# A change to a kernel

A Trainium2 kernel in Tile. Each change is traced through the code before it is run; then its result is given, and at the end why.

## The inputs

From the reference program:

~~~python
kernel_name = 'mk_seq_postln_d1_jaxref_r2_72dee5'
_drawn_inputs = setup_inputs
def setup_inputs(seed: int=0):
    np.random.seed(seed)
    _w = jnp.asarray
    def _L0_attn_setup():
        import jax, jax.numpy as jnp
        import numpy as np
        D_MODEL = 512
        NUM_HEADS = 16
        B, S = (1, 2048)
        key = jax.random.key(seed)
        kx, kq, kk, kv, ko = jax.random.split(key, 5)
        std = (1.0 / D_MODEL) ** 0.5
        def trunc(k):
            return std * jax.random.truncated_normal(k, -3.0, 3.0, (D_MODEL, D_MODEL), dtype=jnp.float32)
        return {'x': jax.random.normal(kx, (B, S, D_MODEL), dtype=jnp.float32), 'W_Q': trunc(kq), 'W_K': trunc(kk), 'W_V': trunc(kv), 'W_O': trunc(ko)}
    _L0_attn_in = _L0_attn_setup()
    def _L0_ffn_setup():
        import jax, jax.numpy as jnp
        import numpy as np
        B, S, D, E = (2, 1024, 512, 8)
        key = jax.random.key(seed)
        ks = jax.random.split(key, 5)
        x = jax.random.normal(ks[0], (B, S, D), dtype=jnp.float32)
        router_w = jax.random.normal(ks[1], (E, D), dtype=jnp.float32) * 0.02
        router_b = jnp.zeros((E,), dtype=jnp.float32)
        expert_w = jax.random.normal(ks[2], (E, D, D), dtype=jnp.float32) * 0.02
        expert_b = jnp.zeros((E, D), dtype=jnp.float32)
        return {'x': x, 'router_w': router_w, 'router_b': router_b, 'expert_w': expert_w, 'expert_b': expert_b}
    _L0_ffn_in = _L0_ffn_setup()
    _d = {'L0_attn_x': _L0_attn_in['x'], 'L0_attn_W_Q': _L0_attn_in['W_Q'], 'L0_attn_W_K': _L0_attn_in['W_K'], 'L0_attn_W_V': _L0_attn_in['W_V'], 'L0_attn_W_O': _L0_attn_in['W_O'], 'L0_ffn_router_w': _L0_ffn_in['router_w'], 'L0_ffn_router_b': _L0_ffn_in['router_b'], 'L0_ffn_expert_w': _L0_ffn_in['expert_w'], 'L0_ffn_expert_b': _L0_ffn_in['expert_b']}
    _x0 = _d['L0_attn_x']
    _d['L0_attn_x'] = jax.random.normal(jax.random.fold_in(jax.random.key(seed), 1), (8, 1024, 512), dtype=_x0.dtype)
    del _x0
    return _d
def setup_inputs(seed=0):
    import zlib
    import numpy as np
    out = dict(_drawn_inputs(seed))
    spreads = {'L0_ffn_router_b': (0.0, 0.1), 'L0_ffn_expert_b': (0.0, 0.347)}
    factors = {}
    for name, (base, spread) in spreads.items():
        noise = np.random.default_rng([zlib.crc32(name.encode()), seed]).standard_normal(out[name].shape)
        drawn = base * np.exp(spread * noise) if base else spread * noise
        out[name] = jnp.asarray(drawn.astype(out[name].dtype))
    for name, factor in factors.items():
        out[name] = (out[name] * factor).astype(out[name].dtype)
    return out
~~~

## The kernel

This version passes the check below.

~~~python
import math
from contextlib import ExitStack
import concourse.bass as bass
import concourse.tile as tile
from concourse import mybir
from concourse._compat import with_exitstack
from concourse.masks import make_identity
F32 = mybir.dt.float32
BF16 = mybir.dt.bfloat16
I32 = mybir.dt.int32
AF = mybir.ActivationFunctionType
ALU = mybir.AluOpType
AX = mybir.AxisListType
PSUM = bass.MemoryType.PSUM
DRAM = bass.MemoryType.DRAM
P = 128
HD = 32
LATE = 2
EPS = 1e-5
MASKED = -1e30
@with_exitstack
def attn_moe_kernel(ctx: ExitStack, tc: tile.TileContext, x, xT, wqT, wkT, wvT, woT, rwT, rb, ewT, eb, out):
    nc = tc.nc
    B, S, D = x.shape
    E = rwT.shape[1]
    NH = D // HD
    NK = D // P
    HG = P // HD
    NQT = S // P
    TT = B * NQT
    T0 = TT - LATE * NQT
    EARLY = -(-(T0 * P - E * (P - 1)) // P)
    LEFT = T0 - EARLY
    T1 = LATE * NQT + LEFT
    TOKS = (T0, T1)
    NTILE = (EARLY, (T1 * P + E * (P - 1)) // P)
    SLOTS = (T0, NTILE[1])
    NTOK = B * S
    scale = 1.0 / math.sqrt(HD)
    const = ctx.enter_context(tc.tile_pool(name="const", bufs=1))
    dram = ctx.enter_context(tc.tile_pool(name="dram", bufs=1, space=DRAM))
    ps_m = ctx.enter_context(tc.tile_pool(name="ps_m", bufs=4, space=PSUM))
    ps_f = ctx.enter_context(tc.tile_pool(name="ps_f", bufs=1, space=PSUM))
    ps_s = ctx.enter_context(tc.tile_pool(name="ps_s", bufs=1, space=PSUM))
    def bank(name, pool=ps_m):
        return pool.tile([P, 512], F32, tag="bank", name=name)
    ident = const.tile([P, P], F32, name="ident")
    make_identity(nc, ident)
    ident_b = const.tile([P, P], BF16, name="ident_b")
    make_identity(nc, ident_b)
    before = const.tile([P, P], F32, name="before")
    nc.gpsimd.memset(before, 1.0)
    nc.gpsimd.affine_select(
        out=before, in_=before, compare_op=ALU.is_gt, fill=0.0, base=0,
        pattern=[[1, P]], channel_multiplier=-1,
    )
    ones = const.tile([P, P], F32, name="ones")
    nc.gpsimd.memset(ones, 1.0)
    eps = const.tile([P, 1], F32, name="eps")
    nc.gpsimd.memset(eps, EPS)
    rev_i = const.tile([P, E], I32, name="rev_i")
    nc.gpsimd.iota(rev_i, pattern=[[-1, E]], base=E, channel_multiplier=0)
    rev = const.tile([P, E], F32, name="rev")
    nc.vector.tensor_copy(rev, rev_i)
    first_i = const.tile([P, max(NTILE)], I32, name="first_i")
    nc.gpsimd.iota(first_i, pattern=[[P, max(NTILE)]], base=0, channel_multiplier=0)
    first = const.tile([P, max(NTILE)], F32, name="first")
    nc.vector.tensor_copy(first, first_i)
    count_i = const.tile([P, P], I32, name="count_i")
    nc.gpsimd.iota(count_i, pattern=[[1, P]], base=0, channel_multiplier=0)
    count_b = const.tile([P, P], BF16, name="count_b")
    nc.vector.tensor_copy(count_b, count_i)
    nc.gpsimd.iota(count_i[:, 0:1], pattern=[[0, 1]], base=0, channel_multiplier=1)
    own_p = const.tile([P, 1], F32, name="own_p")
    nc.vector.tensor_copy(own_p, count_i[:, 0:1])
    rw_sb = const.tile([P, NK, E], F32, name="rw_sb")
    nc.scalar.dma_start(out=rw_sb, in_=rwT.rearrange("(k p) e -> p k e", p=P))
    rb_sb = const.tile([P, E], F32, name="rb_sb")
    nc.scalar.dma_start(out=rb_sb, in_=rb.to_broadcast([P, E]))
    logits = const.tile([P, TT, E], F32, name="logits")
    big = const.tile([P, E, NK, D], F32, name="big")
    x1 = dram.tile([NTOK, D], F32, name="x1")
    route_p = ctx.enter_context(tc.tile_pool(name="route", bufs=1))
    FIELDS = 6
    rec = [None] * 2
    weight = [None] * 2
    gat = [None] * 2
    sca = [None] * 2
    exp_of = [None] * 2
    def tile3(name, shape, dt=F32):
        return route_p.tile(shape, dt, tag=name, name=name)
    def route(s):
        v = {}
        nt, own = TOKS[s], (T0, LATE * NQT)[s]
        sh, sho, sht = [P, nt, E], [P, own, E], [P, NTILE[s], E]
        lg = logits[:, s * T0 : s * T0 + own, :]
        at = lambda name: tile3(name, [P, T0, E])[:, :nt, :]
        values = tile3(f"r_values{s}", [P, nt, FIELDS], BF16)
        GROUP = 4
        eng = nc.vector if s else nc.gpsimd
        def weights():
            v["top"] = top = tile3("r_top", [P, T0])[:, :own]
            nc.vector.tensor_reduce(top, lg, AX.X, ALU.max)
            v["pr"] = pr = at("r_a")[:, :own]
            nc.vector.tensor_tensor(pr, lg, top.unsqueeze(2).to_broadcast(sho), ALU.subtract)
            nc.scalar.activation(pr, pr, AF.Exp)
        def records_of_tokens():
            top, pr = v["top"], v["pr"]
            den = tile3("r_den", [P, T0])[:, :own]
            nc.vector.tensor_reduce(den, pr, AX.X, ALU.add)
            nc.vector.reciprocal(den, den)
            nc.vector.tensor_tensor(pr, pr, den.unsqueeze(2).to_broadcast(sho), ALU.mult)
            nc.vector.tensor_reduce(top, pr, AX.X, ALU.max)
            nc.vector.tensor_scalar_add(values[:, :own, 0], count_b[:, s * T0 : s * T0 + own], 1.0)
            nc.vector.tensor_copy(values[:, :own, 1], own_p.to_broadcast([P, own]))
            part = tile3("r_part", [P, T0])[:, :own]
            nc.vector.tensor_copy(part, top)
            for i in range(3):
                nc.vector.tensor_copy(values[:, :own, 3 + i], part)
                if i < 2:
                    nc.vector.tensor_tensor(part, part, values[:, :own, 3 + i], ALU.subtract)
            if s:
                nc.vector.tensor_copy(
                    values[:, own:, :], rec[0][:, :, EARLY:].rearrange("p f t -> p t f")
                )
        def expert_of_token():
            top, pr = v["top"], v["pr"]
            oh = at("r_b")[:, :own]
            nc.vector.tensor_tensor(oh, pr, top.unsqueeze(2).to_broadcast(sho), ALU.is_equal)
            nc.vector.tensor_tensor(oh, oh, rev.unsqueeze(1).to_broadcast(sho), ALU.mult)
            nc.vector.tensor_reduce(values[:, :own, 2], oh, AX.X, ALU.max)
        def one_hot():
            v["hot"] = hot = at("r_hot")
            nc.vector.tensor_tensor(
                hot, rev.unsqueeze(1).to_broadcast(sh), values[:, :, 2].unsqueeze(2).to_broadcast(sh),
                ALU.is_equal,
            )
        def count(name, which, ps):
            n = nt * E
            nc.tensor.matmul(
                ps[:, :n], lhsT=which, rhs=v["hot"].rearrange("p t e -> p (t e)"), start=True, stop=True
            )
            v[name] = at(f"r_{name}")
            return lambda: nc.vector.tensor_copy(v[name].rearrange("p t e -> p (t e)"), ps[:, :n])
        def running_sum(step, src, dst):
            src, dst = v[src], at(dst)
            nc.vector.tensor_copy(dst[:, :step, :], src[:, :step, :])
            nc.vector.tensor_tensor(dst[:, step:, :], src[:, step:, :], src[:, : nt - step, :], ALU.add)
            v["src"] = dst
        steps, src = [], "each"
        for i in range(math.ceil(math.log2(nt))):
            steps.append(lambda step=2**i, src=src, dst=("r_a", "r_b")[i % 2]: running_sum(step, src, dst))
            src = "src"
        def less(name, a):
            b = tile3(name, [P, E])
            nc.vector.memset(b[:, 0:1], 0.0)
            nc.vector.tensor_copy(b[:, 1:], a[:, : E - 1])
            return b
        def sum_up(a):
            for e in range(1, E):
                nc.vector.tensor_tensor(a[:, e : e + 1], a[:, e : e + 1], a[:, e - 1 : e], ALU.add)
        def ends():
            cnt_i = tile3("r_cnt_i", [P, E], I32)
            nc.vector.tensor_scalar_add(cnt_i, v["src"][:, nt - 1, :], float(P - 1 if s else 0))
            nc.vector.tensor_scalar(
                cnt_i, cnt_i, 7, 7, ALU.logical_shift_right, ALU.logical_shift_left
            )
            v["end"] = end = tile3(f"r_end{s}", [P, E])
            nc.vector.tensor_copy(end, cnt_i)
            sum_up(end)
            if not s:
                nc.vector.tensor_scalar_min(end, end, float(EARLY * P))
            v["base"] = less("r_base", end)
        def left_over():
            v["full"] = full = tile3("r_full", [P, E])
            nc.vector.tensor_tensor(full, v["end"], v["base"], ALU.subtract)
            past = tile3("r_past", [P, E])
            nc.vector.tensor_tensor(past, v["src"][:, nt - 1, :], full, ALU.subtract)
            sum_up(past)
            v["skip"] = skip = less("r_skip", past)
            nc.vector.tensor_tensor(skip, skip, v["end"], ALU.subtract)
            nc.vector.tensor_scalar_add(skip, skip, float(EARLY * P))
        def place():
            pos = v["src"]
            nc.vector.tensor_tensor(pos, pos, v["each"], ALU.subtract)
            nc.vector.tensor_tensor(pos, pos, v["rank"], ALU.add)
        def place_left_over():
            pos, over = v["src"], v["each"]
            nc.vector.tensor_tensor(over, pos, v["full"].unsqueeze(1).to_broadcast(sh), ALU.is_ge)
            nc.vector.tensor_tensor(over, over, v["skip"].unsqueeze(1).to_broadcast(sh), ALU.mult)
            nc.vector.tensor_tensor(pos, pos, over, ALU.add)
        def slot_of_each():
            pos = v["src"]
            nc.vector.tensor_tensor(pos, pos, v["base"].unsqueeze(1).to_broadcast(sh), ALU.add)
            nc.vector.tensor_tensor(pos, pos, v["hot"], ALU.mult)
            slot = tile3("r_slot", [P, T0])[:, :nt]
            nc.vector.tensor_reduce(slot, pos, AX.X, ALU.add)
            both = tile3("r_both", [P, 2, T0], I32)[:, :, :nt]
            nc.vector.tensor_copy(both[:, 1], slot)
            nc.vector.tensor_scalar(both[:, 0], both[:, 1], 7, None, ALU.logical_shift_right)
            nc.vector.tensor_scalar(both[:, 1], both[:, 1], P - 1, None, ALU.bitwise_and)
            v["at"] = at_b = tile3("r_at", [P, 2, T0], BF16)[:, :, :nt]
            nc.vector.tensor_copy(at_b, both)
        def places(t0):
            n = min(GROUP, nt - t0)
            shp, sht = [P, n, P], [P, n, SLOTS[s]]
            name = ("r_a", "r_b")[t0 // GROUP % 2]
            v["in_tile"] = in_tile = tile3(name, [P, GROUP, P], BF16)[:, :n]
            nc.vector.tensor_tensor(
                in_tile, count_b.unsqueeze(1).to_broadcast(shp),
                v["at"][:, 1, t0 : t0 + n].unsqueeze(2).to_broadcast(shp), ALU.is_equal,
            )
            v["tile"] = tile = tile3("r_hot", [P, GROUP, max(SLOTS)], BF16)[:, :n, : SLOTS[s]]
            nc.vector.tensor_tensor(
                tile, count_b[:, : SLOTS[s]].unsqueeze(1).to_broadcast(sht),
                v["at"][:, 0, t0 : t0 + n].unsqueeze(2).to_broadcast(sht), ALU.is_equal,
            )
        def filled(t0):
            n = min(GROUP, nt - t0)
            sh = [P, FIELDS, SLOTS[s]]
            v["fill"] = fill = []
            for i in range(n):
                if i % 2 == 0:
                    pair = tile3(("r_rank", "r_each")[i // 2], [P, 2, FIELDS, max(SLOTS)], BF16)
                fill.append(pair[:, i % 2, :, : SLOTS[s]])
                eng.tensor_tensor(
                    fill[i], v["tile"][:, i].unsqueeze(1).to_broadcast(sh),
                    values[:, t0 + i].unsqueeze(2).to_broadcast(sh), ALU.mult,
                )
        def to_slots(t0, ps):
            n, in_tile = min(GROUP, nt - t0), v["in_tile"]
            ps = ps[:, : FIELDS * SLOTS[s]].rearrange("p (f j) -> p f j", f=FIELDS)
            for i in range(n):
                nc.tensor.matmul(
                    ps, lhsT=in_tile[:, i], rhs=v["fill"][i], start=(i == 0), stop=(i == n - 1)
                )
            def out():
                if t0 == 0:
                    rec[s] = tile3(f"r_rec{s}", [P, FIELDS, SLOTS[s]])
                    nc.vector.tensor_copy(rec[s], ps)
                else:
                    nc.vector.tensor_tensor(rec[s], rec[s], ps, ALU.add)
                if t0 + GROUP < nt:
                    places(t0 + GROUP)
            return out
        def experts_of_tiles():
            past = tile3("r_b", [P, max(NTILE), E])[:, : NTILE[s]]
            nc.vector.tensor_tensor(
                past, first[:, : NTILE[s]].unsqueeze(2).to_broadcast(sht),
                v["end"].unsqueeze(1).to_broadcast(sht), ALU.is_ge,
            )
            ex = tile3("r_ex", [P, max(NTILE)])[:, : NTILE[s]]
            nc.vector.tensor_reduce(ex, past, AX.X, ALU.add)
            exp_of[s] = tile3(f"r_ex_i{s}", [P, NTILE[s]], I32)
            nc.vector.tensor_scalar_min(exp_of[s], ex, float(E - 1))
        def rows():
            n = NTILE[s]
            r = rec[s][:, :, :n]
            weight[s] = tile3(f"r_weight{s}", [P, n])
            nc.vector.tensor_tensor(weight[s], r[:, 3], r[:, 4], ALU.add)
            nc.vector.tensor_tensor(weight[s], weight[s], r[:, 5], ALU.add)
            row, none = tile3("r_row", [P, max(NTILE)])[:, :n], tile3("r_none", [P, max(NTILE)])[:, :n]
            nc.vector.tensor_scalar(row, r[:, 0], -1.0, float(P), ALU.add, ALU.mult)
            nc.vector.tensor_tensor(row, row, r[:, 1], ALU.add)
            nc.vector.tensor_scalar(none, r[:, 0], 0.0, float(NTOK + P), ALU.is_equal, ALU.mult)
            nc.vector.tensor_tensor(row, row, none, ALU.add)
            sca[s] = tile3(f"r_sca{s}", [P, n], I32)
            nc.vector.tensor_copy(sca[s], row)
            gat[s] = tile3(f"r_gat{s}", [P, n], I32)
            nc.vector.tensor_scalar_min(gat[s], row, float(NTOK - 1))
        def wait():
            pass
        def on_bank(f):
            f.bank = True
            return f
        head = [weights, wait, records_of_tokens, expert_of_token, one_hot]
        head += [on_bank(lambda ps: count("rank", before, ps)), on_bank(lambda ps: count("each", ones, ps))]
        then = steps + [ends] + ([] if s else [left_over]) + [place] + ([] if s else [place_left_over])
        then += [slot_of_each, experts_of_tiles]
        if s:
            then = [lambda fs=then[i : i + 2]: [f() for f in fs] for i in range(0, len(then), 2)]
        for t0 in range(0, nt, GROUP):
            if t0:
                then.append(on_bank(lambda ps, t=t0: to_slots(t - GROUP, ps)))
            else:
                then.append(lambda: places(0))
            then.append(lambda t=t0: filled(t))
        return head + then + [on_bank(lambda ps: to_slots((nt - 1) // GROUP * GROUP, ps)), rows]
    AHEAD = 5
    class experts:
        def __init__(self, raw):
            self.raw = raw
            self.got, self.turned, self.y, self.normed = {}, {}, {}, {}
            self.todo = [(s, j) for s in range(2) for j in range(NTILE[s])]
        def prepare(self, st):
            pool = lambda name, bufs: st.enter_context(tc.tile_pool(name=name, bufs=bufs))
            self.fp, bp = pool("ffn", 4), pool("bias", 1)
            self.bias = bp.tile([P, E, D], F32, name="bias")
            nc.sync.dma_start(out=self.bias.rearrange("p e o -> p (e o)"), in_=eb.to_broadcast([P, E * D]))
        def step(self, i):
            todo = self.todo
            self.fetch(i + AHEAD)
            if i + 1 < len(todo):
                self.turn(*todo[i + 1])
            if i < len(todo):
                self.times(*todo[i])
            if i:
                self.store(*todo[i - 1])
            if i < len(todo):
                self.norm(*todo[i])
        def fetch(self, i):
            if i >= len(self.todo):
                return
            s, j = self.todo[i]
            if i % 2 == 0:
                self.pair = self.raw.tile([P, 2, D], F32, tag="raw", name=f"g_{s}_{j}")
            g = self.pair[:, i % 2]
            nc.gpsimd.indirect_dma_start(
                out=g,
                out_offset=None,
                in_=x1[: NTOK if s else T0 * P, :],
                in_offset=bass.IndirectOffsetOnAxis(ap=gat[s][:, j : j + 1], axis=0),
                bounds_check=(NTOK if s else T0 * P) - 1,
                oob_is_err=True,
            )
            e = nc.values_load(
                exp_of[s][0:1, j : j + 1],
                engines=[mybir.EngineType.PE, mybir.EngineType.DVE],
                min_val=0,
                max_val=E - 1,
                skip_runtime_bounds_check_because="a count of at most E, cut to E - 1",
            )
            self.got[s, j] = g, e
        def turn(self, s, j):
            g, _ = self.got[s, j]
            t_ps = bank(f"gT_ps_{s}_{j}")
            for k in range(NK):
                nc.tensor.transpose(t_ps[:, k * P : (k + 1) * P], g[:, k * P : (k + 1) * P], ident)
            gT = self.fp.tile([P, NK, P], F32, tag="gT", name=f"gT_{s}_{j}")
            nc.scalar.copy(gT.rearrange("p k t -> p (k t)"), t_ps)
            self.turned[s, j] = gT
        def times(self, s, j):
            _, e = self.got[s, j]
            gT = self.turned.pop((s, j))
            self.y[s, j] = y_ps = bank(f"y_{s}_{j}")
            for k in range(NK):
                nc.tensor.matmul(
                    y_ps, lhsT=gT[:, k, :],
                    rhs=big[:, bass.ds(e, 1), k, :].rearrange("p a o -> p (a o)"),
                    start=(k == 0), stop=(k == NK - 1),
                )
        def norm(self, s, j):
            (h, e), y_ps = self.got.pop((s, j)), self.y.pop((s, j))
            t = self.fp.tile([P, D], F32, tag="t", name=f"yt_{s}_{j}")
            nc.vector.tensor_tensor(
                t, y_ps, self.bias[:, bass.ds(e, 1), :].rearrange("p a o -> p (a o)"), ALU.add
            )
            nc.vector.scalar_tensor_tensor(h, t, weight[s][:, j : j + 1], h, ALU.mult, ALU.add)
            stats = self.fp.tile([P, 6], F32, tag="stats", name=f"ystats_{s}_{j}")
            nc.vector.bn_stats(stats, h)
            mv = self.fp.tile([P, 2], F32, tag="mv", name=f"ymv_{s}_{j}")
            nc.vector.bn_aggr(mv, stats)
            rstd = self.fp.tile([P, 1], F32, tag="rstd", name=f"yrstd_{s}_{j}")
            nc.scalar.activation(rstd, mv[:, 1:2], AF.Sqrt, bias=eps)
            self.normed[s, j] = h, mv, rstd
        def store(self, s, j):
            h, mv, rstd = self.normed.pop((s, j))
            nc.vector.reciprocal(rstd, rstd)
            nc.vector.tensor_scalar(mv[:, 0:1], mv[:, 0:1], -1.0, rstd, ALU.mult, ALU.mult)
            nc.scalar.activation(h, h, AF.Identity, bias=mv[:, 0:1], scale=rstd)
            nc.gpsimd.indirect_dma_start(
                out=out,
                out_offset=bass.IndirectOffsetOnAxis(ap=sca[s][:, j : j + 1], axis=0),
                in_=h,
                in_offset=None,
                bounds_check=NTOK - 1,
                oob_is_err=False,
            )
    def attention():
        with ExitStack() as st:
            pool = lambda name, bufs: st.enter_context(tc.tile_pool(name=name, bufs=bufs))
            wp, hp, cp, work, small = pool("w", 1), pool("h", 5), pool("ctx", 1), pool("work", 2), pool("small", 4)
            NRAW = 7
            raw = pool("raw", NRAW)
            st2 = ExitStack()
            pool2 = lambda name, bufs: st2.enter_context(tc.tile_pool(name=name, bufs=bufs))
            vp, prob = pool2("v", 1), pool2("prob", 2)
            NG = NH // HG
            NC = S // 512
            NP = B * NG
            HALF = NQT // 2
            w_sb = {name: big[:, i] for i, name in enumerate(("wq", "wk", "wv"))}
            w_sb["wo"] = wp.tile([P, NK, D], F32, name="wo")
            ewT_todo = list(range(E))
            def load_expert(i):
                ewT_todo.remove(i)
                nc.sync.dma_start(out=big[:, i], in_=ewT[i].rearrange("(k p) o -> p k o", p=P))
            ones_b = const.tile([P, P], BF16, name="ones_b")
            nc.gpsimd.memset(ones_b, 1.0)
            wide_mask = const.tile([P, 640], BF16, name="wide_mask")
            nc.gpsimd.memset(wide_mask, 0.0)
            nc.gpsimd.affine_select(
                out=wide_mask[:, 512:], in_=wide_mask[:, 512:], compare_op=ALU.is_ge, fill=-MASKED,
                base=0, pattern=[[-1, P]], channel_multiplier=1,
            )
            parts = const.tile([P, NQT, HG, HD], BF16, name="parts")
            nc.gpsimd.memset(parts, 0.0)
            rwx = const.tile([P, NK, HD], F32, name="rwx")
            nc.gpsimd.memset(rwx, 0.0)
            rwc = const.tile([P, NK, HD], F32, name="rwc")
            nc.gpsimd.memset(rwc, 0.0)
            power = const.tile([P, HALF], F32, name="power")
            nc.gpsimd.memset(power, -0.5)
            xT_sb, Q, K, V, H, MV, ctxT, mT = {}, {}, {}, {}, {}, {}, {}, {}
            def load_w(name, w, k0=0, k1=NK):
                nc.sync.dma_start(
                    out=w_sb[name][:, k0:k1], in_=w.rearrange("(k p) o -> p k o", p=P)[:, k0:k1]
                )
            def load_x(b, c, k0=0, k1=NK):
                xT_sb[b, c] = big[:, 3 + c]
                nc.sync.dma_start(
                    out=xT_sb[b, c][:, k0:k1],
                    in_=xT[b].rearrange("(k p) s -> p k s", p=P)[:, k0:k1, c * 512 : c * 512 + 512],
                )
            def project(mm, out, rest=None, ks=range(NK)):
                def made(ps):
                    for k in ks:
                        for m in range(0, P, HD):
                            mm(ps[m : m + HD, :], k, slice(m, m + HD), k == ks[0], k == ks[-1])
                    return (lambda: out(ps)), rest
                return made
            def in_halves(project_it, *args):
                return [project_it(*args, ks=range(k, k + NK // 2)) for k in (0, NK // 2)]
            def run(made, name):
                out, rest = made(bank(name, ps_f))
                out()
                if rest:
                    rest()
            def project_qk(n, c, name):
                b, g = divmod(n, NG)
                dst = Q if name == "wq" else K
                if c == 0:
                    at = 2 * (name == "wk")
                    dst[n] = big[:, 5 + n % 3, at : at + 2, :].rearrange("p k t -> p (k t)")
                cols = slice(c * 512, c * 512 + 512)
                def mm(ps, k, m, start, stop):
                    nc.tensor.matmul(
                        ps, lhsT=w_sb[name][:, k, g * P : (g + 1) * P][:, m], rhs=xT_sb[b, c][:, k, :],
                        start=start, stop=stop,
                    )
                def out(ps):
                    if name == "wq":
                        nc.vector.tensor_scalar_mul(dst[n][:, cols], ps, -scale)
                    else:
                        nc.vector.tensor_copy(dst[n][:, cols], ps)
                return project(mm, out)
            v_free = list(range(NQT + HALF))
            v_slot = {}
            def project_v(b, i, ks=range(NK)):
                c, o = divmod(i * P, 512)
                def out(ps):
                    if ks[0] == 0:
                        v_slot[b, i] = v_free.pop(0)
                        V[b, i] = vp.tile([P, D], F32, tag=f"V{v_slot[b, i]}", name=f"V_{b}_{i}")
                        nc.vector.tensor_copy(V[b, i], ps)
                    else:
                        nc.vector.tensor_tensor(V[b, i], ps, V[b, i], ALU.add)
                return project(
                    lambda ps, k, m, start, stop: nc.tensor.matmul(
                        ps, lhsT=xT_sb[b, c][:, k, o : o + P][:, m], rhs=w_sb["wv"][:, k, :],
                        start=start, stop=stop,
                    ),
                    out, ks=ks,
                )
            def part(qt, c0, c1, at=0, to=0):
                return qt, c0, c1, at, to + c0
            m_units = [[part(7, 0, 512)], [part(7, 512, 1024)]]
            m_units += [[part(6, 0, 512)], [part(6, 512, 896), part(0, 0, 128, 384, 896)]]
            m_units += [[part(5, 0, 512)], [part(5, 512, 768), part(1, 0, 256, 256, 768)]]
            m_units += [[part(4, 0, 512)], [part(4, 512, 640), part(2, 0, 384, 128, 640)]]
            m_units += [[part(3, 0, 512)]]
            assert S == 1024 and sum(c1 - c0 for us in m_units for _, c0, c1, _, _ in us) == P * 36
            NU = len(m_units)
            low, lowA, sums, raws = {}, {}, {}, {}
            rows_todo, rows_at, logged, split = [], {}, {}, {}
            def maxima(n, u):
                if u == 0:
                    low[n] = small.tile([P, NQT, HG], F32, tag="low", name=f"low_{n}")
                    lowA[n] = small.tile([P, NQT, HG], F32, tag="lowA", name=f"lowA_{n}")
                    sums[n] = small.tile([P, NQT, HG], F32, tag="sums", name=f"sums_{n}")
                tiles = [bank(f"m_{n}_{u}_{h}") for h in range(HG)]
                for qt, c0, c1, at, _ in m_units[u]:
                    for h in range(HG):
                        r = slice(h * HD, h * HD + HD)
                        nc.tensor.matmul(
                            tiles[h][:, at : at + c1 - c0], lhsT=Q[n][r, qt * P : (qt + 1) * P],
                            rhs=K[n][r, c0:c1], start=True, stop=True,
                        )
                for h in range(HG):
                    if m_units[u][0][1] == 0:
                        raws[n, h] = raw.tile([P, S], F32, tag="raw", name=f"raw_{n}_{u}_{h}")
                    for qt, c0, c1, at, to in m_units[u]:
                        w, last = c1 - c0, c1 == (qt + 1) * P
                        least = low[n] if last else lowA[n]
                        nc.vector.tensor_tensor_reduce(
                            out=raws[n, h][:, to : to + w], in0=tiles[h][:, at : at + w],
                            in1=wide_mask[:, 640 - w :] if last else wide_mask[:, :w],
                            scale=1.0, scalar=lowA[n][:, qt, h : h + 1] if c0 else -MASKED,
                            op0=ALU.add, op1=ALU.min, accum_out=least[:, qt, h : h + 1],
                        )
                        if last:
                            rows_todo.append((n, qt, h, raws[n, h], to - c0))
            HALVES_AT = (NU - 4, NU - 2)
            row_cost = lambda qt: (qt + 1) * P + 230
            LOG, SHORT = 2600, 1900
            per_step = (HG * sum(row_cost(qt) for qt in range(NQT)) + LOG + SHORT * len(HALVES_AT)) / NU
            credit = [0.0]
            def exp_sums(t):
                room = NRAW - (HG if m_units[(t + 1) % NU][0][1] == 0 else 0)
                credit[0] = min(credit[0], 700) + per_step - (SHORT if (t - LEAD) % NU in HALVES_AT else 0)
                while rows_todo:
                    held = len({id(r[3]) for r in rows_todo})
                    if credit[0] < row_cost(rows_todo[0][1]) / 2 and held <= room:
                        break
                    n, qt, h, a, to = rows_todo.pop(0)
                    w = (qt + 1) * P
                    credit[0] -= row_cost(qt)
                    nc.scalar.activation(
                        a[:, to : to + w], a[:, to : to + w], AF.Exp, scale=-1.0, bias=low[n][:, qt, h : h + 1],
                        accum_out=sums[n][:, qt, h : h + 1],
                    )
                    if (qt, h) == (m_units[-1][-1][0], HG - 1):
                        nc.scalar.activation(sums[n], sums[n], AF.Ln)
                        credit[0] -= LOG
                        logged[n] = t
            def split_maxima(n):
                t = sums[n]
                nc.vector.tensor_tensor(t, t, low[n], ALU.subtract)
                nc.vector.tensor_copy(parts[:, :, :, 0], t)
                for i in range(1, 3):
                    nc.vector.tensor_tensor(t, t, parts[:, :, :, i - 1], ALU.subtract)
                    nc.vector.tensor_copy(parts[:, :, :, i], t)
            def turn_maxima(n, ps):
                assert split[n]
                t_ps = ps.bitcast(BF16)
                for qt in range(NQT):
                    nc.tensor.transpose(
                        t_ps[:, qt * P : (qt + 1) * P], parts[:, qt].rearrange("p h d -> p (h d)"), ident_b
                    )
                mT[n] = small.tile([P, S], BF16, tag="mT", bufs=2, name=f"mT_{n}")
                return lambda: nc.vector.tensor_copy(mT[n], t_ps)
            s_units = [((0, 0),), ((0, 1), (0, 3)), ((0, 2), (1, 6)), ((1, 0),), ((1, 4),), ((1, 5), (1, 7))]
            s_units += [((1, j),) for j in range(1, 4)]
            assert len(s_units) == NU
            p_sb = {}
            def blocks(u):
                at = 0
                for c, j in s_units[u]:
                    q0 = max(c * 512, j * P)
                    w = c * 512 + 512 - q0
                    yield c, j, q0, w, at
                    at += w
            def exps(n, u):
                if n == NP - 1 and u % 2:
                    tiles = [bank(f"s_{n}_{u}_{h}") for h in range(HG)]
                    takes = [(slice(h, h + 1), tiles[h].unsqueeze(1)) for h in range(HG)]
                else:
                    first = bank(f"s_{n}_{u}_0", ps_f)
                    others = ps_s.tile([P, HG - 1, 512], F32, tag="s", name=f"s_{n}_{u}")
                    tiles = [first] + [others[:, h] for h in range(HG - 1)]
                    takes = [(slice(0, 1), first.unsqueeze(1)), (slice(1, HG), others)]
                for c, j, q0, w, at in blocks(u):
                    for h in range(HG):
                        r = slice(h * HD, h * HD + 3)
                        nc.tensor.matmul(
                            tiles[h][:, at : at + w], lhsT=ones_b[r, :], rhs=mT[n][r, q0 : q0 + w],
                            start=True, stop=False,
                        )
                    for h in range(HG):
                        r = slice(h * HD, h * HD + HD)
                        nc.tensor.matmul(
                            tiles[h][:, at : at + w], lhsT=K[n][r, j * P : (j + 1) * P],
                            rhs=Q[n][r, q0 : q0 + w], start=False, stop=True,
                        )
                p_sb[n, u] = p = prob.tile([P, HG, 512], F32, tag="p", name=f"p_{n}_{u}")
                for hs, scores in takes:
                    nc.scalar.activation(p[:, hs], scores, AF.Exp, scale=-1.0)
                for c, j, q0, w, at in blocks(u):
                    if j * P >= c * 512:
                        nc.gpsimd.affine_select(
                            out=p[:, :, at : at + P], in_=p[:, :, at : at + P], compare_op=ALU.is_ge,
                            fill=0.0, base=0, pattern=[[0, HG], [1, P]], channel_multiplier=-1,
                        )
            CTX_BUFS = (NG + 1, NG + 3)
            had = {}
            def ctx_of(n, o, w):
                c, o = divmod(o, 512)
                return ctxT[n, c][:, o : o + w]
            def values(n, u, pool=ps_m):
                b, g = divmod(n, NG)
                ps = bank(f"pv_{n}_{u}", pool)
                p = p_sb.pop((n, u))
                parts, end = {}, 0
                for c, j, q0, w, at in blocks(u):
                    new = c not in parts
                    if new:
                        end += w
                        parts[c] = w, end
                    for h in range(HG):
                        ch = (g * HG + h) * HD
                        nc.tensor.matmul(
                            ps[h * HD : h * HD + HD, parts[c][1] - w : parts[c][1]],
                            lhsT=V[b, j][:, ch : ch + HD], rhs=p[:, h, at : at + w],
                            start=new, stop=(c, j) == [x for x in s_units[u] if x[0] == c][-1],
                        )
                    if g == NG - 1 and c == NC - 1:
                        v_free.append(v_slot.pop((b, j)))
                def add():
                    for c, (w, end) in parts.items():
                        if (n, c) not in ctxT:
                            ctxT[n, c] = cp.tile([P, 512], F32, tag=f"ctx{c}", bufs=CTX_BUFS[c], name=f"ctx_{n}_{c}")
                        here = ps[:, end - w : end]
                        new = max(0, had.get((n, c), 512) - (512 - w))
                        if new > 0:
                            nc.vector.tensor_copy(ctxT[n, c][:, 512 - w : 512 - w + new], here[:, :new])
                            had[n, c] = 512 - w
                        if new < w:
                            to = ctxT[n, c][:, 512 - w + new :]
                            nc.vector.tensor_tensor(to, here[:, new:], to, ALU.add)
                return add
            def fetch_h(b, qt):
                if (b, qt) not in H and qt < NQT:
                    H[b, qt] = hp.tile([P, D], F32, tag="h", name=f"h_{b}_{qt}")
                    nc.sync.dma_start(out=H[b, qt], in_=x[b, qt * P : (qt + 1) * P, :])
            rstd = {}
            later = []
            def output(b, qt, ks=range(NK)):
                def out(o_ps):
                    h = H[b, qt]
                    nc.vector.tensor_tensor(h, o_ps, h, ALU.add)
                def rest():
                    if qt == 0:
                        MV[b] = small.tile([P, NQT, 2], F32, tag="mv", name=f"mv_{b}")
                        rstd[b] = small.tile([P, NQT], F32, tag="rstd", name=f"rstd_{b}")
                    stats = small.tile([P, 6], F32, tag="stats", name=f"stats_{b}_{qt}")
                    nc.vector.bn_stats(stats, H[b, qt])
                    nc.vector.bn_aggr(MV[b][:, qt, :], stats)
                    q0 = qt - HALF + 1
                    if q0 % HALF == 0:
                        r = rstd[b][:, q0 : qt + 1]
                        nc.vector.tensor_scalar_add(r, MV[b][:, q0 : qt + 1, 1], EPS)
                        nc.gpsimd.tensor_tensor(r, r, power[:, :HALF], ALU.pow)
                        later.extend(lambda q=q: normalize(b, q) for q in range(q0, qt + 1))
                        if qt == NQT - 1:
                            later.insert(1, lambda: finish_logits(b))
                made = project(
                    lambda ps, k, m, start, stop: nc.tensor.matmul(
                        ps, lhsT=ctx_of(b * NG + k, qt * P, P)[:, m], rhs=w_sb["wo"][:, k, :],
                        start=start, stop=stop,
                    ),
                    out, rest if ks[-1] == NK - 1 else None, ks,
                )
                def fetch_and_make(ps):
                    fetch_h(b, qt)
                    fetch_h(b, qt + 1)
                    return made(ps)
                return fetch_and_make
            def normalize(b, qt):
                h, t = H.pop((b, qt)), b * NQT + qt
                nc.vector.tensor_scalar(
                    h, h, MV[b][:, qt, 0:1], rstd[b][:, qt : qt + 1], ALU.subtract, ALU.mult
                )
                nc.sync.dma_start(out=x1[t * P : (t + 1) * P, :], in_=h)
            def center_router():
                ps = bank("rw_mean")
                for k in range(NK):
                    nc.tensor.matmul(ps[:, :E], lhsT=ones, rhs=rw_sb[:, k, :], start=(k == 0), stop=(k == NK - 1))
                mean = small.tile([P, E], F32, tag="rw_mean", bufs=1, name="rw_mean_sb")
                nc.vector.tensor_scalar_mul(mean, ps[:, :E], 1.0 / D)
                for k in range(NK):
                    nc.vector.tensor_tensor(rwx[:, k, :E], rw_sb[:, k, :], mean, ALU.subtract)
            def router_of_ctx(k):
                cell = {}
                def turn(ps):
                    for o in range(NK):
                        nc.tensor.transpose(
                            ps[:, o * P : (o + 1) * P], w_sb["wo"][:, k, o * P : (o + 1) * P], ident
                        )
                    cell["t"] = hp.tile([P, D], F32, tag="h", name=f"woT_{k}")
                    return (lambda: nc.vector.tensor_copy(cell["t"], ps)), None
                def times(ps):
                    for o in range(NK):
                        nc.tensor.matmul(
                            ps[:, :E], lhsT=cell["t"][:, o * P : (o + 1) * P], rhs=rwx[:, o, :E],
                            start=(o == 0), stop=(o == NK - 1),
                        )
                    return (lambda: nc.vector.tensor_copy(rwc[:, k, :E], ps[:, :E])), None
                return [turn, times]
            L = {}
            LW = S // NK
            def logits_part(b, ks, of_x, ps):
                ps = ps[:, :LW]
                for k in ks:
                    for j in range(NK):
                        c, o = divmod(j * LW, 512)
                        rhs = xT_sb[b, c][:, k, o : o + LW] if of_x else ctx_of(b * NG + k, j * LW, LW)
                        nc.tensor.matmul(
                            ps[j * HD : (j + 1) * HD, :], lhsT=(rwx if of_x else rwc)[:, k, :], rhs=rhs,
                            start=(k == ks[0]), stop=(k == ks[-1]),
                        )
                def out():
                    if b not in L:
                        L[b] = work.tile([P, LW], F32, tag="l", name=f"l_{b}")
                        nc.vector.tensor_copy(L[b], ps)
                    else:
                        nc.vector.tensor_tensor(L[b], ps, L[b], ALU.add)
                return out
            def turn_logits(b, ps):
                ps = ps[:, : NQT * E]
                n = LW // P
                for o in range(n):
                    nc.tensor.matmul(
                        ps[:, o * NK * E : (o + 1) * NK * E], lhsT=L[b][:, o * P : (o + 1) * P],
                        rhs=ident.rearrange("p (j r) -> p j r", r=HD)[:, :, :E], start=True, stop=True,
                    )
                return lambda: nc.vector.tensor_copy(
                    logits[:, b * NQT : (b + 1) * NQT, :].rearrange("p (j o) e -> p j o e", o=n),
                    ps.rearrange("p (o j e) -> p j o e", o=n, e=E),
                )
            def finish_logits(b):
                a, sh = logits[:, b * NQT : (b + 1) * NQT, :], [P, NQT, E]
                nc.vector.tensor_tensor(a, a, rstd[b].unsqueeze(2).to_broadcast(sh), ALU.mult)
                nc.vector.tensor_tensor(a, a, rb_sb.unsqueeze(1).to_broadcast(sh), ALU.add)
                if b in (B - LATE - 1, B - 1):
                    pieces.extend(route(b // (B - 1)))
            LEAD = NU + 3
            pieces = []
            free_at = {(NP - 4, 0): [2], (NP - 3, NU - 2): [0, 1, 3, 4]}
            for i in range(3):
                free_at[NP - 3 + i, NU - 1] = [5 + (NP - 3 + i) % 3]
            def maxima_at(t):
                if t < NP * NU:
                    maxima(*divmod(t, NU))
            def after_maxima(t):
                for n in [n for n in logged if logged[n] < t]:
                    del logged[n]
                    split_maxima(n)
                    split[n] = True
            for k in range(NK):
                load_x(0, 0, k, k + 1)
                load_w("wq", wqT, k, k + 1)
            load_w("wk", wkT)
            load_x(0, 1)
            load_w("wv", wvT)
            load_w("wo", woT)
            for c in range(NC):
                for name in ("wq", "wk"):
                    run(project_qk(0, c, name), f"{name}_0_{c}")
            fill = [project_qk(1, c, name) for c in range(NC) for name in ("wq", "wk")]
            fill += [project_v(0, i) for i in range(NQT)]
            for t in range(LEAD):
                maxima_at(t)
                if fill:
                    run(fill.pop(0), f"f_{t}")
                exp_sums(t)
                after_maxima(t)
                if t == LEAD - 1:
                    center_router()
            turn_maxima(0, bank("mT_ps_0"))()
            moe = experts(raw)
            for n in range(NP):
                b, g = divmod(n, NG)
                fill = []
                if n + 2 < NP:
                    fill += [project_qk(n + 2, c, name) for c in range(NC) for name in ("wq", "wk")]
                if b == B - 1 and g < NG - 1:
                    first_qt, end_qt = ((0, HALF), (HALF, HALF + 2), (HALF + 2, NQT))[g]
                    todo = [(output, b - 1, qt) for qt in range(first_qt, end_qt)]
                elif g < 2:
                    todo = [(output, b - 1, qt) for qt in range(g * HALF, (g + 1) * HALF) if b]
                    if not b:
                        fill += [f for k in range(g * 2, g * 2 + 2) for f in router_of_ctx(k)]
                elif b + 1 < B:
                    todo = [(project_v, b + 1, i) for i in range((g - 2) * HALF, (g - 1) * HALF)]
                else:
                    todo = [(output, b, qt) for qt in range(HALF)]
                if len(fill) + len(todo) == NU - 1 and todo:
                    a, c, d, e = [f(*args) for f, *args in todo[:1]] + [in_halves(*todo[1])] + [f(*args) for f, *args in todo[2:]]
                    fill += [a, c[0], d, c[1], e]
                else:
                    fill += [f(*args) for f, *args in todo]
                slots = range(HALF, NU) if n == NP - 1 else range(NU)
                made = dict(zip(slots, fill))
                assert len(made) == len(fill)
                small_ones = {u: [] for u in range(NU)}
                late = HALVES_AT[1]
                if g == 0:
                    if b:
                        small_ones[late].append(lambda ps: logits_part(b - 1, [NG - 1], False, ps))
                    small_ones[late].append(lambda ps: logits_part(b, [0, 1], True, ps))
                elif g == 1:
                    if b:
                        small_ones[HALVES_AT[0]].append(lambda ps: turn_logits(b - 1, ps))
                    small_ones[late].append(lambda ps: logits_part(b, [2, 3], True, ps))
                else:
                    ks = [0, 1] if g == 2 else [2]
                    small_ones[late].append(lambda ps: logits_part(b, ks, False, ps))
                if n + 1 < NP:
                    small_ones[NU - 1].append(lambda ps: turn_maxima(n + 1, ps))
                waits = n >= NP - 2
                for u in range(NU):
                    t = n * NU + u + LEAD
                    exps(n, u)
                    maxima_at(t)
                    if later:
                        later.pop(0)()
                    extra, f = small_ones[u], made.get(u)
                    piece = None
                    if pieces and (not hasattr(pieces[0], "bank") or len(extra) < 2):
                        piece = pieces.pop(0)
                        if hasattr(piece, "bank"):
                            extra, piece = extra + [piece], None
                    outs = []
                    if n == NP - 1:
                        outs.append(values(*divmod(n * NU + u - 1, NU), ps_f if u % 2 and not f else ps_m))
                    if f:
                        out, rest = f(bank(f"f_{n}_{u}", ps_f))
                        outs.append(out)
                    if n == NP - 2 and u:
                        outs.append(values(n, u - 1, ps_m if f else ps_f))
                    for i, e in enumerate(extra):
                        outs.append(e(bank(f"e_{n}_{u}_{i}", ps_m)))
                    if not waits:
                        outs.append(values(n, u))
                    for out in outs:
                        out()
                    exp_sums(t)
                    if f and rest:
                        rest()
                    after_maxima(t)
                    if piece:
                        piece()
                    if g == 1 and b + 1 < B and u == late:
                        for c in range(NC):
                            load_x(b + 1, c)
                    if n == NP - 1 and u > NU - 1 - AHEAD:
                        assert not pieces and not rows_todo
                        moe.fetch(u - NU + AHEAD)
                    if (n, u) in free_at:
                        for i in free_at[n, u]:
                            load_expert(i)
            values(NP - 1, NU - 1)()
            st2.close()
            moe.prepare(st)
            logits_part(B - 1, [NG - 1], False, bank("lc_last"))()
            moe.turn(*moe.todo[0])
            run(output(B - 1, HALF), "o_last_0")
            later.pop(0)()
            assert not ewT_todo
            for i in range(len(moe.todo) + 1):
                qt = HALF + 1 + i
                if qt < NQT:
                    run(output(B - 1, qt), f"o_last_{i + 1}")
                if i == 0:
                    turn_logits(B - 1, bank("lt_last"))()
                assert i + AHEAD != EARLY or not pieces
                moe.step(i)
                if later:
                    later.pop(0)()
                elif pieces:
                    piece = pieces.pop(0)
                    if hasattr(piece, "bank"):
                        piece(bank(f"route_{i}"))()
                    else:
                        piece()
    with tc.manual_schedule():
        attention()
def kernel(L0_attn_x, L0_attn_W_Q, L0_attn_W_K, L0_attn_W_V, L0_attn_W_O,
           L0_ffn_router_w, L0_ffn_router_b, L0_ffn_expert_w, L0_ffn_expert_b):
    import numpy as np
    import concourse.bacc as bacc
    from concourse.bass_utils import run_bass_kernel_spmd
    x = np.asarray(L0_attn_x)
    ew = np.asarray(L0_ffn_expert_w)
    arrays = {
        "x": x,
        "xT": x.transpose(0, 2, 1),
        "wqT": np.asarray(L0_attn_W_Q).T,
        "wkT": np.asarray(L0_attn_W_K).T,
        "wvT": np.asarray(L0_attn_W_V).T,
        "woT": np.asarray(L0_attn_W_O).T,
        "rwT": np.asarray(L0_ffn_router_w).T,
        "rb": np.asarray(L0_ffn_router_b).reshape(1, -1),
        "ewT": ew.transpose(0, 2, 1),
        "eb": np.asarray(L0_ffn_expert_b).reshape(1, -1),
    }
    nc = bacc.Bacc("TRN2", target_bir_lowering=False, num_devices=1)
    ins, args = {}, []
    for name, a in arrays.items():
        a = np.ascontiguousarray(a)
        ins[f"in_{name}"] = a
        args.append(nc.dram_tensor(f"in_{name}", a.shape, mybir.dt.from_np(a.dtype), kind="ExternalInput").ap())
    b, s, d = x.shape
    args.append(nc.dram_tensor("out_0", (b * s, d), F32, kind="ExternalOutput").ap())
    with tile.TileContext(nc) as tc:
        attn_moe_kernel(tc, *args)
    r = run_bass_kernel_spmd(nc, [ins], core_ids=[0])
    return r.results[0]["out_0"].reshape(b, s, d)
~~~

## The check

Each version is built for the chip and then run in the instruction-level simulator with its race detector on. The run must end, and the outputs must be finite and agree with the reference within bounds. A version can fail by a data race, a semaphore race, a deadlock, NaN or inf, wrong values, a read of memory that it has not written, or a refusal by the build. The simulator fills memory that was never written with NaN and refuses most reads of bytes that still belong to an earlier tile. Tile gives a tile its slot at its first write; tiles of one tag take their slots in the order in which the code first writes them, while other ready work may be reordered; a deadlock over slots is found when the kernel is built. The race detector takes semaphore waits and drains, with what follows from them, as order. Queue order serves between TensorE's matmuls and transposes, except in the row-tile case below; on another engine it does not order a compute instruction's write after an earlier compute instruction's read, whatever the distance. It also counts as data races, when nothing orders them, two engines on one PSUM bank and 32-partition quadrant, reads included; two matmuls from different row tiles of one tiling mode into one bank and quadrant; and two Pool instructions in which different Q7 cores both read or both write the same 16 partitions, the cores being counted from each operand's start partition. A wait on an engine's compute instruction covers its earlier compute instructions. Most reads of SBUF or PSUM bytes last written under another tensor's name are refused, padding included.

## Change 1, to the kernel above

~~~diff
--- before.py
+++ after.py
@@ -111,10 +111,12 @@
             nc.vector.reciprocal(den, den)
             nc.vector.tensor_tensor(pr, pr, den.unsqueeze(2).to_broadcast(sho), ALU.mult)
             nc.vector.tensor_reduce(top, pr, AX.X, ALU.max)
+        def numbers():
             nc.vector.tensor_scalar_add(values[:, :own, 0], count_b[:, s * T0 : s * T0 + own], 1.0)
             nc.vector.tensor_copy(values[:, :own, 1], own_p.to_broadcast([P, own]))
+        def weight_parts():
             part = tile3("r_part", [P, T0])[:, :own]
-            nc.vector.tensor_copy(part, top)
+            nc.vector.tensor_copy(part, v["top"])
             for i in range(3):
                 nc.vector.tensor_copy(values[:, :own, 3 + i], part)
                 if i < 2:
@@ -273,8 +275,9 @@
         def on_bank(f):
             f.bank = True
             return f
-        head = [weights, wait, records_of_tokens, expert_of_token, one_hot]
-        head += [on_bank(lambda ps: count("rank", before, ps)), on_bank(lambda ps: count("each", ones, ps))]
+        head = [weights, wait, records_of_tokens, numbers, expert_of_token, one_hot]
+        head += [on_bank(lambda ps: count("rank", before, ps)), weight_parts]
+        head += [on_bank(lambda ps: count("each", ones, ps))]
         then = steps + [ends] + ([] if s else [left_over]) + [place] + ([] if s else [place_left_over])
         then += [slot_of_each, experts_of_tiles]
         if s:
@@ -409,6 +412,7 @@
             nc.gpsimd.memset(rwx, 0.0)
             rwc = const.tile([P, NK, HD], F32, name="rwc")
             nc.gpsimd.memset(rwc, 0.0)
+            spare = const.tile([P, 1], F32, name="spare")
             power = const.tile([P, HALF], F32, name="power")
             nc.gpsimd.memset(power, -0.5)
             xT_sb, Q, K, V, H, MV, ctxT, mT = {}, {}, {}, {}, {}, {}, {}, {}
@@ -531,6 +535,7 @@
                     )
                     if (qt, h) == (m_units[-1][-1][0], HG - 1):
                         nc.scalar.activation(sums[n], sums[n], AF.Ln)
+                        nc.scalar.activation(spare, eps, AF.Exp)
                         credit[0] -= LOG
                         logged[n] = t
             def split_maxima(n):
@@ -549,8 +554,8 @@
                     )
                 mT[n] = small.tile([P, S], BF16, tag="mT", bufs=2, name=f"mT_{n}")
                 return lambda: nc.vector.tensor_copy(mT[n], t_ps)
-            s_units = [((0, 0),), ((0, 1), (0, 3)), ((0, 2), (1, 6)), ((1, 0),), ((1, 4),), ((1, 5), (1, 7))]
-            s_units += [((1, j),) for j in range(1, 4)]
+            s_units = [((0, 0),), ((0, 1), (0, 3)), ((0, 2), (1, 6)), ((1, 0),), ((1, 5), (1, 7)), ((1, 1),), ((1, 4),)]
+            s_units += [((1, j),) for j in range(2, 4)]
             assert len(s_units) == NU
             p_sb = {}
             def blocks(u):
@@ -827,7 +832,7 @@
                         out, rest = f(bank(f"f_{n}_{u}", ps_f))
                         outs.append(out)
                     if n == NP - 2 and u:
-                        outs.append(values(n, u - 1, ps_m if f else ps_f))
+                        outs.append(values(n, u - 1))
                     for i, e in enumerate(extra):
                         outs.append(e(bank(f"e_{n}_{u}_{i}", ps_m)))
                     if not waits:
~~~

### Trace

**Step 1. The hunks.**
- a: `records_of_tokens` is cut in three. `numbers` gets fields 0 and 1 of `values`. `weight_parts` gets everything from `part = ...` down, reading `v["top"]`. Tags `r_part`, `r_top`, `r_values{s}`.
- b: `head` becomes weights, wait, records_of_tokens, numbers, expert_of_token, one_hot, rank, weight_parts, each.
- c: a new const tile `spare`, [P, 1].
- d: `nc.scalar.activation(spare, eps, AF.Exp)` after each Ln.
- e: `s_units` is reordered from index 4 on; pool `prob`, PSUM of scores, `v_free`, `had`.
- f: for n = NP - 2, `values(n, u - 1)` always takes a bank of `ps_m`.

**Step 2. Constants.** B = 8, S = 1024, D = 512, so NQT = 8, TT = 64, T0 = 48, NK = NG = 4, NP = 32, NU = 9. EARLY = ceil((6144 - 1016) / 128) = 41, LEFT = 7, T1 = 23. In `route(0)`, nt = own = 48. In `route(1)`, nt = 23 and own = 16.

**Step 3. Hunk a, round 0.** Is every field of `values` written before it is read? `numbers` writes fields 0 and 1, `expert_of_token` field 2, `weight_parts` fields 3 to 5, each over `:own`, which is all 48 columns. `one_hot` reads field 2 only, after `expert_of_token`. `filled` reads all six fields, long after `weight_parts`. `top` has its own tag `r_top`, and after its second `tensor_reduce` nothing writes it before `weight_parts`. Round 0 closes.

**Step 4. Hunk a, round 1.** The diff stops at `if i < 2:`; the unchanged lines behind it stay in the same function, now `weight_parts`:
`if s:` / `nc.vector.tensor_copy(values[:, own:, :], rec[0][:, :, EARLY:].rearrange(...))`.
This copy fills columns 16 to 22 of all six fields, field 2 included. Is it still ahead of the readers? The new order is `numbers`, `expert_of_token`, `one_hot`, rank, `weight_parts`. `numbers` and `expert_of_token` write `values[:, :own, ...]`, columns 0 to 15. `one_hot` then reads `values[:, :, 2].unsqueeze(2).to_broadcast(sh)` with `sh = [P, 23, E]`, so columns 16 to 22 of field 2 as well.

Who wrote those bytes before? `values = tile3(f"r_values{s}", ...)`: the tag `r_values1` is used by this tile alone, in a `route` pool open to the end, so no earlier tile of the tag held the slot. Its first write is `numbers` at columns 0 to 15. Seven bf16 elements of field 2 per partition are therefore unwritten when `one_hot` reads them. In the old order the copy stood inside `records_of_tokens`, ahead of `one_hot`.

Could scheduling put the copy first? The code runs under `tc.manual_schedule()`, and a dependency tracker sees a read followed by a write, so the copy is held behind the read.

**Step 5. What follows from that read.** The bytes are NaN by the simulator's fill. If the read went through, `is_equal` against NaN would give 0, so `hot` would be zero in the seven left-over columns, their tokens would go uncounted in `rank` and `each`, and `slot_of_each` would multiply by 0 and give them slot 0. Rows would collide there, and outputs would be wrong. That is the second consequence; the unwritten read comes first.

**Step 6. Hunk b, lengths.** Does a longer list trip an assert? Round 0 has 9 + 12 + 24 + 2 = 47 pieces. `finish_logits(5)` runs at n = 26, u = 1, and one piece may go per step from that step: 8 + 36 + 5 = 49 by n = 31, u = 4, where `assert not pieces` first stands. Only n = 28, u = 7 has two extras already, costing at most one step. 48 of 49 fits. Round 1 has 9 + 5 + 12 + 2 = 28 pieces. In the last loop `finish_logits(7)` runs at i = 3, three normalizations take i = 4 to 6, and pieces take 7 to 34; `i + AHEAD != EARLY` asks at i = 36. Both asserts hold.

**Step 7. Hunks c and d.** `spare` is 4 bytes per partition; growth is small. `eps` is written by a Pool memset at the start. ScalarE may read and write SBUF [P, 1] operands. `spare` is never read, and repeated writes are all by ScalarE on a tile whose accesses Tile tracks. Nothing is found.

**Step 8. Hunk e, context sums.** New units: u4 = (1,5),(1,7); u5 = (1,1); u6 = (1,4); u7 = (1,2); u8 = (1,3). For c = 1, `had` starts at 512. At u2, (1,6) has w = 256: copy into 256 to 511, had = 256. At u3, (1,0) has w = 512: copy into 0 to 255, add the rest, had = 0. From u4 on every unit only adds, in any order. Within u4, (1,5) starts 384 columns and (1,7) accumulates into the last 128 without a start, on columns the first matmul wrote; the PSUM page of the Trainium skill says such a matmul adds where the bit is set. Widths sum to 384 + 128 = 512, one bank. All blocks still occur once.

**Step 9. Hunk e, V slots.** At g = 3, four new V tiles are first written at u4, u5, u6 and u8, since `in_halves` puts the second half at u7. Frees now come as 6 at u2, 0 at u3, 5 and 7 at u4, 1 at u5, 4 at u6. `values(n, u)` appends before the `out` calls pop, so four pops find 6, 0, 5, 7. No pop finds the list empty, and each old V's last c = 0 use (u0 to u2) is past. This closes on `v_free.append(v_slot.pop((b, j)))`.

**Step 10. Hunk f.** At n = 30, `ps_m` has four banks. `maxima` takes four while t < 288, up to u = 5, and VectorE empties them by reductions issued before the `values` matmuls. Then at most one `values` bank and three extras (two plus a banked piece only if fewer than two stood) are open before the `out` calls. Four suffice, so no cycle over slots appears.

**Step 11. Weighing.** The build should go through, the asserts hold, and the attention half is intact. The fault is in round 1: `one_hot` reads field 2 of columns 16 to 22 of `r_values1` before the copy from `rec[0]` that now sits in `weight_parts`. It is certain on every schedule. The forecast is a read of memory never written; NaN on the way and wrong values are the weaker alternatives, being the same defect seen later.

Verdict before the run: it reads memory that it has not written, or goes out of bounds (chance of passing: 3 in 100).

### Result

The version read memory that it had not written, or went out of bounds.

~~~text
RuntimeError: Attempt to read data for sbuf tensor r_values1_19973 (id: 1479) accessed memory that's partially uninitialized
~~~

## Trying a fix

Step 4 found this fault: `r_values1` in the message is the tile of `route(1)`, of which `one_hot` reads field 2 in columns 16 to 22 before `weight_parts` copies them from `rec[0]`. That copy must stand ahead of `one_hot`; `numbers` is such a place and keeps the split.

~~~diff
--- before.py
+++ after.py
@@ -115,4 +115,8 @@
             nc.vector.tensor_scalar_add(values[:, :own, 0], count_b[:, s * T0 : s * T0 + own], 1.0)
             nc.vector.tensor_copy(values[:, :own, 1], own_p.to_broadcast([P, own]))
+            if s:
+                nc.vector.tensor_copy(
+                    values[:, own:, :], rec[0][:, :, EARLY:].rearrange("p f t -> p t f")
+                )
         def weight_parts():
             part = tile3("r_part", [P, T0])[:, :own]
@@ -122,8 +126,4 @@
                 if i < 2:
                     nc.vector.tensor_tensor(part, part, values[:, :own, 3 + i], ALU.subtract)
-            if s:
-                nc.vector.tensor_copy(
-                    values[:, own:, :], rec[0][:, :, EARLY:].rearrange("p f t -> p t f")
-                )
         def expert_of_token():
             top, pr = v["top"], v["pr"]
~~~

The copy fills all six fields of columns 16 to 22 before `one_hot`, and every other writer keeps to `:own`, so nothing overwrites it. `rec[0]` is complete, since round 0 ends before round 1 is queued. The piece counts stay at 47 and 28, within both asserts, and no tile is added. The remaining risk is a second fault in the reordered `s_units` or the `ps_m` banks at n = 30, which looks small. Chance of passing: 93 in 100.

The patched version passed the check.

The run confirms that with the copy in `numbers` the round-1 records are written in time and that nothing else in change 1 fails the check; it was not run on a chip. The patch cures the fault and gives up no part of the change: the split, `spare`, the new `s_units` and the `ps_m` bank stay. No run tested those hunks alone. No other printed place needs mending.

## Why change 1 failed

The deciding rule, that a read of unwritten memory is refused, comes from the check and the message; the order comes from the code. Before the change the copy from `rec[0]` ended `records_of_tokens`, ahead of `one_hot`, and that alone protected the full-width read. The fault would also be real on a chip (not run): `one_hot` would compare whatever the bytes held, and the counts and slots of up to seven tiles of tokens would be wrong.

The trace in hindsight. The forecast was right, and by the real cause: step 4 followed the tail behind `if i < 2:` into `weight_parts`. One false step. Step 10 allows "three extras"; `len(extra) < 2` limits a step to two, and at n = 30 `small_ones` holds at most one, so one `values` bank and two extras is the most. Its conclusion stands. The counts of step 6, 47 and 28 pieces, recount correctly. Step 5's wrong slots were not run. The patched version keeps all the other hunks and passes, which settles the doubts of steps 6 to 10 for the simulator with the hunks taken together.

To carry over. When a function is split and its parts are reordered, follow the unchanged lines at its tail into the new part, and check for each column range, not only each field, that its write still precedes the first read that covers it.
